# A change to a kernel

A Trainium2 kernel in raw Bass. Each change is traced through the code before it is run; then its result is given, and at the end why.

## The inputs

From the reference program:

~~~python
kernel_name = 'mk_decoder_preln_d1_seqx_r8_9f9217'
~~~

The reference program's inputs, by name, type and shape:

~~~text
x: float32 [128, 64, 128]
ctx_1024: float32 [128, 64, 128]
mask_Bx1xSxS2_bf0: bool [128, 1, 64, 64]
L0_attn_qkv_w: float32 [384, 128]
L0_attn_qkv_b: float32 [384]
L0_attn_out_w: float32 [128, 128]
L0_attn_out_b: float32 [128]
L0_xattn_wq_w: float32 [128, 128]
L0_xattn_wq_b: float32 [128]
L0_xattn_wk_w: float32 [128, 128]
L0_xattn_wk_b: float32 [128]
L0_xattn_wv_w: float32 [128, 128]
L0_xattn_wv_b: float32 [128]
L0_xattn_wo_w: float32 [128, 128]
L0_xattn_wo_b: float32 [128]
L0_xattn_ln_g: float32 [128]
L0_xattn_ln_b: float32 [128]
L0_ffn_centroids: float32 [8, 128]
L0_ffn_ln_g: float32 [8, 128]
L0_ffn_ln_b: float32 [8, 128]
L0_ffn_w1: float32 [8, 512, 128]
L0_ffn_b1: float32 [8, 512]
L0_ffn_w2: float32 [8, 128, 512]
L0_ffn_b2: float32 [8, 128]
~~~

## The kernel

This version passes the check below. Parts that the changes do not touch are left out, as marked.

~~~python
from contextlib import ExitStack
import numpy as np
import concourse.bass as bass
from concourse import mybir
FP32 = mybir.dt.float32
F32R = mybir.dt.float32r
BF16 = mybir.dt.bfloat16
I32 = mybir.dt.int32
U32 = mybir.dt.uint32
ALU = mybir.AluOpType
ACT = mybir.ActivationFunctionType
AX = mybir.AxisListType
P = 128
D = 128
H, HD = 16, 8
SQ = 64
J = 2
TG = J * P
E, F = 8, 512
FC = F // P
EPS = 1e-5
NEG = -1.0e30
RB = 12
ROW = 136
C_M, C_V, C_RS, C_A, C_R, C_C, C_AL, C_ID = range(D, D + 8)
class Steps:
    def __init__(self, sem, names, total):
        self.sem, self.names, self.next, self.total = sem, names.split(), 0, total
    def at(self, n, name):
# ... lines 30 to 32 left out
    def done(self, name):
        assert self.names[self.next] == name, (self.names[self.next], name)
        self.next = (self.next + 1) % len(self.names)
        return self.sem, 1
# ... lines 37 to 42 left out
    def done(self, name):
        return self.piece[name].done(name)
class Group:
    def __init__(self, c, it=None):
        self.c, self.it = c, it
        self.n = c if it is None else it * 2 + c
        self.half = c // 2 if it is None else it + c // 2
        self.par = c % 2
    def back(self, k):
        return Group(self.c - k, self.it)
# ... lines 53 to 55 left out
    def __init__(self, c, it=None, step=0):
        self.c, self.it, self.step = c, it, step
# ... lines 58 to 67 left out
def wait_for(eng, sem, v, alone=False):
    if not isinstance(v, int):
        eng.wait_ge(sem, v)
        if alone or eng.engine in (mybir.EngineType.Pool, mybir.EngineType.SP):
# ... lines 72 to 74 left out
def wait(eng, steps, n, name, alone=False):
    if isinstance(steps, Stage):
        steps = steps.piece[name]
    wait_for(eng, steps.sem, steps.at(n, name), alone)
def wait_dma(eng, sems, g, count=1):
    wait_for(eng, sems[g.par], (g.half + 1) * (16 * count))
def decoder_kernel(nc, x, ctx, mask, wself, wcross, bcol, brow, cent, w1t, lngb, b1c, w2t, b2r,
                   consts, negq, negk, padc, out):
    NB = x.shape[0]
    T = NB * SQ
    NT = T // P
    NG = NT // J
    CAP = T + P
    NBLK = NT + E - 1
# ... lines 89 to 97 left out
    with es:
        def sb(name, shape, dt=FP32):
            return es.enter_context(nc.sbuf_tensor(name, shape, dt))
        def two(name, shape, dt=FP32):
            return [sb(f"{name}_{i}", shape, dt) for i in range(2)]
# ... lines 103 to 109 stand in the diff
        bc = sb("bc", [P, 6])
        br = sb("br", [P, 6, D])
        BO, BO2, LNG, LNB = (br[:, i, :] for i in range(4))
# ... lines 113 to 119 left out
        cf = sb("cf", [P, 4 * SQ + D + P + 4 + 4 + E + NT + P + NBLK])
        o = 0
        rope = [cf[:, i * SQ:(i + 1) * SQ] for i in range(4)]
        o += 4 * SQ
        headmask = cf[:, o:o + D]
# ... lines 125 to 131 stand in the diff
        tokid = cf[:, o:o + NT]
        o += NT
        trif = cf[:, o:o + P]
        o += P
# ... lines 136 to 151 stand in the diff
        bo = sb("bo", [P, 2 * D + 3 * E], BF16)
        part = [sb(f"part{i}", [P, 4 * D + 3 * E], BF16) for i in range(3)]
        rest = [sb(f"rest{i}", [P, 4 * D + 3 * E]) for i in range(2)]
        half = sb("half", [P, 2 * J])
        headmask64 = sb("headmask64", [P, SQ])
# ... lines 157 to 168 left out
        xT = two("xT", [P, TG])
        t1 = two("t1_", [P, 2, TG])
        t2 = two("t2_", [P, 2, TG])
        t3 = two("t3_", [P, 2, TG])
        qk = two("qk", [P, 2, TG])
# ... lines 174 to 180 stand in the diff
        on = two("on", [P, J, 2, 8, HD])
        ont = two("ont", [P, J, 2, 2, 32])
        xr = two("xr", [P, J, D])
        cin = two("cin", [P, J, D])
        cxT = two("cxT", [P, TG])
        x1 = two("x1", [P, J, D])
# ... lines 187 to 251 left out
        quad = es.enter_context(nc.psum_tensor("quad", [P, 4, 512], FP32))
        side = es.enter_context(nc.psum_tensor("side", [P, 4, 512], FP32))
        bank = [quad[:, i, :] for i in range(4)] + [side[:, i, :] for i in range(4)]
        M = bank[0:2]
# ... lines 256 to 259 left out
        def stage_steps(name, pieces):
            return Stage(name, pieces, NG, sem)
        pe_f = stage_steps("pe_front", "xT | QK | V")
        pe_s = stage_steps("pe_scores_for_max", "s0 s1 s2 s3 | m")
        pe_a = stage_steps("pe_attention", "s0 s1 s2 s3 | p0 | p1")
# ... lines 265 to 271 stand in the diff
        dv_l = stage_steps("dve_norm_x", "b0 b1 a0 a1")
        dv_f = stage_steps("dve_front", "q1 q2 k1 k2 | sh")
        dv_s = stage_steps("dve_maxima", "m0 | m1")
        ac_s = stage_steps("act_maxima", "x")
        dv_a = stage_steps("dve_attention", "ot | rd | tr")
        dv_t = stage_steps("dve_cross", "x1 | b0 b1 a0 a1 | mt | y1")
        dv_r = stage_steps("dve_route", "w0 w1 | b0 b1 a0 a1 | ab | af | g | i0 i1 | f | o | al | rk | tot | pr | sl | si")
        po_l = stage_steps("pool_norm_x", "eps pow")
        po_f = stage_steps("pool_front", "qk | lo")
        po_a = stage_steps("pool_attention", "n0 n1")
        po_t = stage_steps("pool_cross", "eps neg pow mr | x1b | eps2 std pow2 | zg")
        po_r = stage_steps("pool_route", "eps eps2 pow | R mr | z")
# ... lines 284 to 289 stand in the diff
        d_rope = sem("dma_rotation")
        d_const = sem("dma_constants")
# ... lines 292 to 298 left out
        s_centre = sem("setup_centred_weights")
        s_tab = sem("block_table")
        s_part = sem("setup_output_bias")
        s_kv = sem("setup_key_value_bias")
# ... lines 303 to 308 stand in the diff
        s_zero = sem("setup_vector_zeros")
        s_pool = sem("setup_pool")
# ... lines 311 to 329 left out
        def stage(g, back, op, *args):
            if g.back(back).within(NG):
                op(g.back(back), *args)
        def rounds(one, count, early=None):
# ... lines 334 to 337 left out
        BANK = {
# ... lines 339 to 361 left out
        }
        MOVED = {"ranks": NG - 3, "projected": NG - 1, "attended": NG - 2, "x1_turned": NG - 2,
# ... lines 364 to 370 stand in the diff
        SETUP = bank[3]
        EARLY_AT = (NG - 4, NG - 1, NG, NG + 1, NG + 2, NG + 3)
        def first(eng, g, sem_, count):
            if g.n == 0:
                eng.wait_ge(sem_, count)
        @block.sync
        def _(sp):
            i1 = 4 * SQ + D + P
            def late_loads(i):
                if i == 0:
                    for dst, src in ((cf[:, i1:cf.shape[1]], consts[:, i1:cf.shape[1]]), (nqf[:, :], negq),
                                     (nkf[:, :], negk)):
                        sp.dma_start(dst, src).then_inc(d_const, 16)
                if i == 1:
                    for dst, src in ((br[:, :, :].rearrange("p a d -> p (a d)"), brow.partition_broadcast(P)),
# ... lines 386 to 388 left out
                        sp.dma_start(dst, src).then_inc(d_bias, 16)
# ... lines 390 to 394 left out
                if k == 0:
                    sp.dma_start(mk[:, :, :], m_rows).then_inc(d_mask, 16)
                    for dst, src in ((gb[:, :, :], lngb), (b1[:, :, :], b1c), (padt[:, :], padc)):
                        sp.dma_start(dst, src).then_inc(d_late, 16)
# ... lines 399 to 401 left out
                if 0 <= k < 2 * E:
                    part = slice(k // 2, k // 2 + 1)
                    if k % 2 == 0:
                        sp.dma_start(w1[:, part, :], w1t[:, part, :]).then_inc(d_weights, 16)
                    else:
                        sp.dma_start(w2[:, part, :, :], w2t[:, part, :, :]).then_inc(d_weights, 16)
            def load_x(g):
                wait(sp, ac_l, g.n - 2, "n")
# ... lines 410 to 412 left out
            def load_again(g):
                wait(sp, dv_t, g.n - 2, "x1")
                sp.dma_start(xr[g.par][:, :, :],
                             x_rows[bass.ds(g.n * TG, TG), :].rearrange("(j p) d -> p j d", j=J)
                             ).then_inc(d_xr[g.par], 16)
            def load_ctx(g):
                wait(sp, pe_t, g.n - 2, "cT")
# ... lines 420 to 427 stand in the diff
            sp.wait_ge(s_padt, 1)
            sp.dma_start(rows[E * CAP:E * CAP + P, :], padt[:, :]).then_inc(d_pad, 16)
            def fetch(b):
                if b.c >= RB:
                    wait_out(sp, b.on(4 - RB))
                wait_b(sp, "dve_yo", b.n - RB)
                at = nc.sync.value_load(bti[0:1, 1, bass.ds(b.n, 1)], min_val=0, max_val=E * CAP)
                sp.dma_start(rb[b.c % RB][:, :], rows[bass.ds(at, P), :]).then_inc(d_rb[b.c % RB], 16)
            sp.wait_ge(s_tab, 1)
            sp.wait_ge(d_s[0], 16 * J * ((GT + 1) // 2))
            sp.wait_ge(d_s[1], 16 * J * (GT // 2))
            for c in range(NB1 - 4):
                fetch(Block(c))
            sp.wait_ge(s_pads, 1)
            for e in range(E):
                at = nc.sync.value_load(pri[0:1, e:e + 1], min_val=0, max_val=(e + 1) * CAP - P)
                sp.dma_start(rows[bass.ds(at, P), :], padt[:, :]).then_inc(d_pad, 16)
            for c in range(NB1 - 4, NB1):
                fetch(Block(c))
            sp.wait_ge(d_pad, 16 * (E + 1))
            sp.wait_ge(s_tab, 2)
            sp.wait_ge(d_s[0], 16 * J * ((NG + 1) // 2))
            sp.wait_ge(d_s[1], 16 * J * (NG // 2))
# ... lines 451 to 455 left out
        def _(pe):
            mm, tr = nc.tensor.matmul, nc.tensor.transpose
# ... lines 458 to 517 left out
            def constants():
                pe.wait_ge(d_bias, 16 * N_BIAS)
                pe.wait_ge(s_masks, 1)
                to = SETUP
                mm(to[:, 0:D], bvx[:, :], WO, start=True, stop=True)
                mm(to[:, D:2 * D], mean_m[:, :], wc[:, 0, :], start=True, stop=True)
                mm(to[:, 2 * D:2 * D + E], mean_m[:, :], cT, start=True, stop=True).then_inc(s_pe, 1)
                setup["bank"] = to
            def x_turned(g):
                wait(pe, ac_l, g.n, "n")
                free(g, "x_turned")
                for j in range(J):
                    last = tr(BANK["x_turned"][:, j * P:(j + 1) * P], xn[g.par][:, j, :], identf)
                last.then_inc(*pe_f.done("xT"))
            def queries_keys(g):
# ... lines 533 to 539 stand in the diff
                    constants()
            def values(g):
                first(pe, g, s_centre, 1)
                wait(pe, ac_f, g.n, "xT")
                free(g, "values")
                for j in range(J):
                    last = mm(BANK["values"][:, j * D:(j + 1) * D], xT[g.par][:, j * P:(j + 1) * P], WV,
                              start=True, stop=True)
                last.then_inc(*pe_f.done("V"))
            def max_scores(g):
                first(pe, g, s_zero, 4)
# ... lines 551 to 560 stand in the diff
                        for r_ in range(4):
                            strip = slice(32 * r_, 32 * r_ + 32)
                            last = mm(quad[64 * b:64 * b + 64, r_, 256 * j:256 * j + 256],
                                      qk[g.par][strip, 0, own], ex[g.par][strip, :, 1, own],
                                      start=False, stop=j == J - 1, tile_position=(32 * r_, 64 * b))
                            if j == J - 1 and b == 1:
                                last.then_inc(*pe_s.done(f"s{r_}"))
            def max_rows(g):
                first(pe, g, s_zero, 4)
                wait(pe, ac_f, g.n, "hi")
# ... lines 571 to 588 stand in the diff
                        for r_ in range(4):
                            strip = slice(32 * r_, 32 * r_ + 32)
# ... lines 591 to 601 stand in the diff
                    wait(pe, ac_f, g.n, "V1")
                    free(g, "weighted")
                to = BANK["weighted"].rearrange("p (j a r q) -> p j a r q", j=J, a=2, r=4)
                for r_ in (2 * h_, 2 * h_ + 1):
                    for j in range(J):
                        for i in range(4):
                            last = mm(to[32 * i:32 * i + 32, j, :, r_, :], vau[g.par][:, j, 4 * r_ + i, :],
                                      prob[g.par][:, r_, (4 * j + i) * SQ:(4 * j + i + 1) * SQ],
                                      start=True, stop=True, tile_position=(0, 32 * i))
                last.then_inc(*pe_a.done(f"p{h_}"))
# ... lines 612 to 669 left out
            def values_keys(g):
# ... lines 671 to 673 left out
                for j in range(J):
                    for c in range(2):
                        strip = slice(64 * c, 64 * c + 64)
                        for b in range(2):
                            rows_ = slice(64 * b, 64 * b + 64)
                            last = mm(BANK[f"values_keys{b}"][strip, j * SQ:(j + 1) * SQ], kv2[g.par][rows_, j, 0, strip],
                                      kv2[g.par][rows_, j, 1, strip], start=True, stop=True,
                                      tile_position=(64 * b, 64 * c))
                last.then_inc(*pe_t.done("gram"))
            def attended(g):
# ... lines 684 to 686 left out
                for j in range(J):
                    for b in range(2):
                        own = slice((2 * j + b) * SQ, (2 * j + b + 1) * SQ)
                        for c in range(2):
                            strip = slice(64 * c, 64 * c + 64)
# ... lines 692 to 818 left out
                    ranks(g31)
        @block.scalar
# ... lines 821 to 837 stand in the diff
                for j in range(J):
                    last = act(xn[g.par][:, j, :], xin[g.par][:, j, :], ACT.Copy, scale=rs["L"][g.par][:, j:j + 1])
                last.then_inc(*ac_l.done("n"))
            def x_turned(g):
                wait(ac, pe_f, g.n - 2, "QK")
                wait(ac, pe_f, g.n - 2, "V")
                wait(ac, pe_f, g.n, "xT")
                cp(xT[g.par][:, :], BANK["x_turned"][:, 0:TG]).then_inc(*ac_f.done("xT"))
                if g.n == 1:
                    masks()
            def values(g):
                first(ac, g, s_pool, 2)
                wait(ac, pe_a, g.n - 2, "p1")
                wait(ac, pe_f, g.n, "V")
                for b in range(2):
                    cp(vau[g.par][64 * b:64 * b + 64, :, :, 16 * b:16 * b + HD],
# ... lines 854 to 883 stand in the diff
                act(prob[g.par][:, 2 * h_:2 * h_ + 2, :], quad[:, 2 * h_:2 * h_ + 2, :], ACT.Exp
                    ).then_inc(*ac_a.done(f"e{h_}"))
            def ctx_turned(g):
                wait(ac, pe_t, g.n - 2, "KV")
                wait(ac, pe_t, g.n, "cT")
                if g.n == CT:
                    cp(woT[:, :], BANK["ctx_turned"][:, TG:TG + P])
                    act(kr, BANK["ctx_turned"][:, TG + P:TG + P + 3 * E], ACT.Copy, scale=float(D)
                        ).then_inc(s_turn, 1)
                cp(cxT[g.par][:, :], BANK["ctx_turned"][:, 0:TG]).then_inc(*ac_t.done("cT"))
# ... lines 894 to 898 left out
            def norm_x1(g):
                wait(ac, pe_t, g.n - 2, "xT")
                wait(ac, dv_t, g.n - 2, "y1")
                wait(ac, po_t, g.n, "mr")
                for j in range(J):
                    last = act(xn1[g.par][:, j, 0:D], x1[g.par][:, j, :], ACT.Identity, scale=rs["T"][g.par][:, j:j + 1],
                               bias=mr[g.par][:, j:j + 1])
# ... lines 906 to 940 left out
            def turned(b, e):
                wait_b(ac, "pe_xT", b.n)
                act(xhT[b.c % 2][:, :], XT(b)[:, 0:P], ACT.Identity, scale=gb[:, 0, bass.ds(e, 1)],
                    bias=gb[:, 1, bass.ds(e, 1)]).then_inc(*ffn["act_xT"].done("act_xT"))
            def relu(b, e):
                u = b.c % 2
                wait_b(ac, "pe_h", b.n)
                for c in range(2):
                    last = act(hT[u][:, c, :], HT[u][0][:, c * P:(c + 1) * P], ACT.Relu,
                               bias=b1[:, bass.ds(e, 1), c])
# ... lines 951 to 959 left out
            def base(b):
# ... lines 961 to 963 left out
                act(bs[q][:, :], rb[q][:, 0:D], ACT.Identity, scale=rb[q][:, C_R:C_R + 1],
                    bias=rb[q][:, C_C:C_C + 1]).then_inc(*ffn["act_base"].done("act_base"))
            def first_two(b):
                ac.wait_ge(d_late, 16 * N_LATE)
                ac.wait_ge(d_weights, 16 * N_WEIGHTS)
# ... lines 969 to 973 left out
            def one(g):
# ... lines 975 to 984 left out
                stage(g, 2, cross_keys_values)
                stage(g, 4, cross_queries)
# ... lines 987 to 1000 stand in the diff
            g28, g29, g30, g31 = (Group(NG - k) for k in (4, 3, 2, 1))
            def step(b, e0, last):
# ... lines 1003 to 1046 left out
        def _(dv):
            v = nc.vector
            def stats(stage, g, src, dst, key, b, a):
                for j in range(J):
                    v.bn_stats(stat[key][g.par][:, j, :], src(j)).then_inc(*stage.done(f"{b}{j}"))
                for j in range(J):
                    wait(dv, stage, g.n, f"{b}{j}")
# ... lines 1054 to 1080 stand in the diff
                v.tensor_scalar(rank8[:, :], iota8, -1.0, float(E), ALU.mult, ALU.add)
                for c in range(2):
                    at = slice(64 * c, 64 * c + 64)
                    v.tensor_copy(headmask64[at, :], headmask[at, 64 * c:64 * c + 64])
                dv.wait_ge(s_pool, 2)
                for k in range(2):
                    v.memset(ohb[k][:, J, :], 0.0)
                    v.memset(xn1[k][:, :, D:D + 3 * E], 0.0)
                    for b in range(2):
                        last = v.memset(vau[k][64 * b:64 * b + 64, :, :, 16 * b + HD:16 * b + HD + 1], 1.0)
                last.then_inc(s_vec, 1)
            def in_parts(src, to, k, done, second):
                own = slice(k * 2 * D, k * 2 * D + src.shape[1])
                p0, p1, p2 = (part[i][:, own] for i in range(3))
                r1, r2 = (rest[i][:, own] for i in range(2))
                at = 1 if done is s_part else 0
                if not second:
                    v.tensor_copy(p0, src).then_inc(done, 1)
                    dv.wait_ge(done, at + 1)
                    v.tensor_tensor(r1, src, p0, ALU.subtract).then_inc(done, 1)
                    dv.wait_ge(done, at + 2)
                    v.tensor_copy(p1, r1).then_inc(done, 1)
                    v.tensor_scalar(to, p0, identf[:, 0:1], None, ALU.mult).then_inc(done, 1)
# ... lines 1104 to 1113 left out
            def centred():
# ... lines 1115 to 1123 left out
                v.tensor_tensor(cT, cT, from_[:, 2 * D:2 * D + E], ALU.subtract).then_inc(s_gain, 1)
# ... lines 1125 to 1131 left out
                v.tensor_scalar(gc[:, 0:E], cT, ln_c[:, 1:2], None, ALU.mult).then_inc(s_gain, 1)
                dv.wait_ge(s_gain, 2)
                v.tensor_scalar(kd[:, 0:E], gc[:, 0:E], ln_c[:, 0:1], None, ALU.mult).then_inc(s_gain, 1)
# ... lines 1135 to 1143 left out
            def stats_x(g):
                wait(dv, po_l, g.n - 2, "eps")
                wait_dma(dv, d_x, g)
                stats(dv_l, g, lambda j: xin[g.par][:, j, :], lambda j: mv["L"][g.par][:, j, :], "L", "b", "a")
# ... lines 1148 to 1158 stand in the diff
                    for k, buf in enumerate((t1, t2)):
                        v.scalar_tensor_tensor(
                            buf[g.par][:, i, :].rearrange("p (s t) -> p s t", t=SQ),
                            BANK["queries_keys"][:, i * TG:(i + 1) * TG].rearrange("p (s t) -> p s t", t=SQ),
                            bc[:, 2 * i:2 * i + 1], rope[2 * i + k].unsqueeze(1).broadcast_to((P, 2 * J, SQ)),
                            ALU.add, ALU.mult).then_inc(*dv_f.done(f"{name}{k + 1}"))
            def partners(g):
                wait(dv, po_f, g.n - 2, "qk")
# ... lines 1167 to 1173 stand in the diff
                wait(dv, ac_f, g.n - 2, "hi")
                wait(dv, po_f, g.n - 2, "lo")
                wait(dv, pe_s, g.n, f"s{2 * h_ + 1}")
                v.tensor_reduce(mx[g.par][:, 2 * h_:2 * h_ + 2, :],
                                quad[:, 2 * h_:2 * h_ + 2, :].rearrange("p r (h k) -> p r h k", k=SQ),
                                AX.X, ALU.max).then_inc(*dv_s.done(f"m{h_}"))
                if g.n == 0 and h_ == 1:
                    picks()
            def weighted_turned(g):
                wait(dv, po_a, g.n - 2, "n1")
                wait(dv, pe_a, g.n, "p1")
                v.transpose(ot[g.par][:, :, :, :, :].rearrange("p j x b t -> p (j x b t)"),
                            BANK["weighted"]).then_inc(*dv_a.done("ot"))
            def inverse(g):
                wait(dv, po_a, g.n - 2, "n1")
                wait(dv, dv_a, g.n, "ot")
                v.reciprocal(rd[g.par][:, :, :, :], ot[g.par][:, :, :, :, HD]).then_inc(*dv_a.done("rd"))
# ... lines 1191 to 1353 left out
            def early_table(k):
# ... lines 1355 to 1383 left out
                if k == 4:
# ... lines 1385 to 1389 left out
                    v.tensor_tensor(used[:, 1:E], least[:, 1:E], least[:, 0:E - 1], ALU.subtract).then_inc(s_early, 1)
                if k == 5:
                    dv.wait_ge(s_early, 12)
                    v.tensor_tensor(skip_e[:, :], used[:, 1:E + 1], used[:, 0:E], ALU.subtract).then_inc(s_early, 1)
                    v.tensor_scalar(used_0[:, :], used[:, 0:1], float(P), None, ALU.mult).then_inc(s_early, 1)
# ... lines 1395 to 1398 left out
            def setup(i):
# ... lines 1400 to 1402 left out
                if i == LOAD_AT + 4:
                    dv.wait_ge(d_late, 16 * N_LATE)
# ... lines 1405 to 1408 left out
                v.tensor_reduce(pen[:, :], mk[:, :, :], AX.X, ALU.max).then_inc(s_mask, 1)
                dv.wait_ge(s_mask, 1)
                v.tensor_scalar(pen[:, :], pen[:, :], -3.0e38, 1.0e38, ALU.mult, ALU.mult
# ... lines 1412 to 1417 stand in the diff
                g2, n2 = geb[:, NB1:NBLK, :], gnb[:, NB1:NBLK, :]
                if k == 0:
# ... lines 1420 to 1424 left out
                if k == 2:
                    dv.wait_ge(s_chain, 2)
                    v.tensor_tensor(nbf[:, :], ti[:, :], used[:, 0:E], ALU.subtract).then_inc(s_chain, 1)
                if k == 3:
                    dv.wait_ge(s_chain, 3)
                    v.tensor_tensor(below[:, :, :], upto[:, :, :], nbf[:, :].unsqueeze(1).broadcast_to((P, E, E)),
                                    ALU.mult).then_inc(s_chain, 1)
                    v.scalar_tensor_tensor(step_e[:, :], nbf[:, :], -float(P), skip_e[:, :], ALU.mult, ALU.add)
                if k == 4:
                    dv.wait_ge(s_chain, 4)
                    v.tensor_reduce(cum[:, :], below[:, :, :], AX.X, ALU.add).then_inc(s_chain, 1)
                if k == 5:
                    dv.wait_ge(s_chain, 5)
                    v.tensor_tensor(g2, blkno[:, 0:NB2].unsqueeze(2).broadcast_to(two_),
                                    cum[:, :].unsqueeze(1).broadcast_to(two_), ALU.is_ge).then_inc(s_chain, 1)
# ... lines 1440 to 1561 left out
        def _(po):
# ... lines 1563 to 1568 left out
            def std_x(g):
# ... lines 1570 to 1572 left out
                v.tensor_scalar(u[:, :], mv["L"][g.par][:, :, 1], EPS, None, ALU.add).then_inc(*po_l.done("eps"))
                wait(po, po_l, g.n, "eps")
                v.tensor_tensor(rs["L"][g.par][:, :], u[:, :], half[:, 0:J], ALU.pow).then_inc(*po_l.done("pow"))
# ... lines 1576 to 1582 stand in the diff
                v.tensor_tensor(qk[g.par][:, :, :], t1[g.par][:, :, :], t3[g.par][:, :, :], ALU.subtract
                                ).then_inc(*po_f.done("qk"))
# ... lines 1585 to 1592 stand in the diff
                for b in range(2):
                    v.tensor_tensor(on[g.par][:, :, b, :, :],
                                    ot[g.par][:, :, :, b, 0:HD],
                                    rd[g.par][:, :, :, b].unsqueeze(3).broadcast_to((P, J, 8, HD)), ALU.mult
                                    ).then_inc(*po_a.done(f"n{b}"))
            def std_x1(g):
                m, u, r_ = mv["T"][g.par], ve["T"][g.par], rs["T"][g.par]
# ... lines 1600 to 1604 left out
                v.tensor_scalar(ng[g.par][:, :], m[:, :, 0], -1.0, None, ALU.mult).then_inc(*po_t.done("neg"))
                wait(po, po_t, g.n, "eps")
                v.tensor_tensor(r_[:, :], u[:, :], half[:, 0:J], ALU.pow).then_inc(*po_t.done("pow"))
                wait(po, po_t, g.n, "pow")
                v.tensor_tensor(mr[g.par][:, :], ng[g.par][:, :], r_[:, :], ALU.mult).then_inc(*po_t.done("mr"))
            def offset_x1(g):
# ... lines 1611 to 1613 left out
                v.tensor_tensor(x1[g.par][:, :, :], x1[g.par][:, :, :],
                                LNB.unsqueeze(1).broadcast_to((P, J, D)), ALU.add).then_inc(*po_t.done("x1b"))
# ... lines 1616 to 1677 left out
            v.memset(half[:, :], -0.5)
            v.memset(mean_m[:, :], 1.0 / D)
# ... lines 1680 to 1685 stand in the diff
                number = rb[b.c % RB][:, C_ID:C_ID + 1].bitcast(I32)
                wait_b(po, "dve_yo", b.n)
# ... lines 1688 to 1740 left out
def _constants(nb):
# ... lines 1742 to 1748 left out
    scale = 1.0 / np.sqrt(np.float64(HD))
    dk = float(np.float32(np.sqrt(np.float16(HD))) + np.float32(1e-8))
    own = (p[:, None] // HD == p[None, :] // HD) / dk
    own4 = (p[:, None] % 32) // HD == np.arange(4)
    own4s = np.where(p[:, None] < 96, own4, p[:, None] % 4 == np.arange(4))
# ... lines 1754 to 1757 left out
    consts = np.concatenate([np.asarray(c, np.float32) for c in cols], axis=1)
# ... lines 1759 to 1761 left out
    earlier = np.arange(SQ)[None, :] < q[:, None]
# ... lines 1763 to 1766 left out
def kernel(x, ctx_1024, mask_Bx1xSxS2_bf0, L0_attn_qkv_w, L0_attn_qkv_b, L0_attn_out_w, L0_attn_out_b,
# ... lines 1768 to 1779 left out
    bcol = np.stack([bq, bq[partner], bk, bk[partner], a(L0_xattn_wq_b), bv], axis=1)
    brow = np.concatenate([a(L0_attn_out_b), a(L0_xattn_wo_b), a(L0_xattn_ln_g), a(L0_xattn_ln_b),
                           a(L0_xattn_wk_b), a(L0_xattn_wv_b)])
    consts, negq, negk, pad = _constants(x.shape[0])
# ... lines 1784 to 1802 left out
~~~

## The check

Each version is built for the chip and then run in the instruction-level simulator with its race detector on. The run must end, and the outputs must be finite and agree with the reference within bounds. A version can fail by a data race, a semaphore race, a deadlock, NaN or inf, wrong values, a read of memory that it has not written, or a refusal by the build. The simulator fills memory that was never written with NaN and refuses most reads of bytes that still belong to an earlier tile. The race detector takes semaphore waits and drains, with what follows from them, as order. Queue order serves between TensorE's matmuls and transposes, except in the row-tile case below; on another engine it does not order a compute instruction's write after an earlier compute instruction's read, whatever the distance. It also counts as data races, when nothing orders them, two engines on one PSUM bank and 32-partition quadrant, reads included; two matmuls from different row tiles of one tiling mode into one bank and quadrant; and two Pool instructions in which different Q7 cores both read or both write the same 16 partitions, the cores being counted from each operand's start partition. A wait on an engine's compute instruction covers its earlier compute instructions. Most reads of SBUF or PSUM bytes last written under another tensor's name are refused, padding included.

## Change 1, to the kernel above

~~~diff
--- before.py
+++ after.py
@@ -103,7 +103,7 @@
         def sem(name):
             return es.enter_context(nc.semaphore(name))
         ws = sb("ws", [P, 6, D])
-        WQ, WQR, WK, WKR, WV, WO = (ws[:, i, :] for i in range(6))
+        WQP, WKP, WV, WO = (ws[:, i, :] for i in (1, 3, 4, 5))
         wcx = sb("wcx", [P, 4 * D + E])
         wc = wcx[:, 0:4 * D].rearrange("p (i d) -> p i d", i=4)
         WOX = wcx[:, 3 * D:4 * D + E]
@@ -125,7 +125,6 @@
         o += D
         identf = cf[:, o:o + P]
         o += P
-        own4, own4s = cf[:, o:o + 4], cf[:, o + 4:o + 8]
         o += 8
         iota8 = cf[:, o:o + E]
         o += E
@@ -136,16 +135,17 @@
         blkno = cf[:, o:o + NBLK]
         nqf = sb("nqf", [P, SQ])
         nkf = sb("nkf", [P, SQ])
-        negq_b = sb("negq_b", [P, 512], BF16)
-        own16 = sb("own16", [P, 16])
-        own32 = sb("own32", [P, 2, 16])
-        own_i = sb("own_i", [P, 4])
-        own_r = sb("own_r", [P, 4])
+        own_s = sb("own_s", [P, 32])
+        sel = sb("sel", [P, 2, 4])
+        ends = sb("ends", [P, 2, 2])
+        late_k = sb("late_k", [P, 32], BF16)
+        early_q = sb("early_q", [P, 32], BF16)
+        row_q = sb("row_q", [P, 2, 2, SQ], BF16)
+        row_kk = sb("row_kk", [P, 2, 2, SQ], BF16)
         ii = sb("ii", [P, 2, SQ], BF16)
         wop = sb("wop", [P, D])
         pick = sb("pick", [P, 4, 2, SQ], BF16)
-        shift = two("shift", [P, J, 4, SQ], BF16)
-        ident_b = sb("ident_b", [P, P], BF16)
+        shift = two("shift", [P, J * SQ], BF16)
         tri_b = sb("tri_b", [P, P], BF16)
         ones_b = sb("ones_b", [P, P], BF16)
         bkv = sb("bkv", [P, 2 * D], BF16)
@@ -174,7 +174,7 @@
         ex = two("ex", [P, 4, 2, TG])
         vau = two("vau", [P, J, H, 32])
         mx = two("mx", [P, 4, J * 4])
-        mt = two("mt", [P, J, 2, 4, 4], BF16)
+        mt = two("mt", [P, J, 4, 32], BF16)
         prob = two("prob", [P, 4, 512])
         ot = two("ot", [P, J, 8, 2, 16])
         rd = two("rd", [P, J, 8, 2])
@@ -265,7 +265,7 @@
         pe_t = stage_steps("pe_cross", "cT | out | KV | xT | gram | Q2 | A | o2")
         pe_r = stage_steps("pe_route", "rank")
         ac_l = stage_steps("act_norm_x", "n")
-        ac_f = stage_steps("act_front", "xT | V0 V1 | x0 x1 x2 x3 | hi")
+        ac_f = stage_steps("act_front", "xT | V0 V1 | hi")
         ac_a = stage_steps("act_exp", "e0 | e1")
         ac_t = stage_steps("act_cross", "cT | kv | n | xT | Q2 | A | s0 s1")
         ac_r = stage_steps("act_route", "id | ea al1 | neg")
@@ -284,6 +284,7 @@
         d_x = [sem(f"dma_x{i}") for i in range(2)]
         d_xr = [sem(f"dma_x_again{i}") for i in range(2)]
         d_c = [sem(f"dma_ctx{i}") for i in range(2)]
+        d_by = [sem(f"dma_by_head{i}") for i in range(2)]
         d_s = [sem(f"dma_scatter{i}") for i in range(2)]
         d_ident = sem("dma_identity")
         d_wself = sem("dma_self_weights")
@@ -303,6 +304,7 @@
         s_mean = sem("setup_row_means")
         s_gain = sem("setup_routing_weights")
         s_turn = sem("setup_turned_weights")
+        s_clear = sem("setup_cleared_heads")
         s_masks = sem("setup_scalar_masks")
         s_pads = sem("pad_rows_known")
         s_padt = sem("pad_row_numbers")
@@ -364,7 +366,7 @@
                  "cross_queries": NG - 2, "cross_output": NG - 2}
         def at(use, g):
             return bank[1] if use in MOVED and g.n >= MOVED[use] else BANK[use]
-        N_CONST, N_BIAS, N_LATE, N_WEIGHTS = 3, 10, 4, 2 * E
+        N_CONST, N_BIAS, N_LATE, N_WEIGHTS, N_ROPE = 3, 10, 4, 2 * E, 10
         LOAD_AT, WEIGHTS_AT = 4, 10
         KV_READY, OUT_READY, KV_WHOLE, OUT_WHOLE = 8, 9, 3, 4
         CT = 2
@@ -420,8 +422,16 @@
                 sp.dma_start(cin[g.par][:, :, :],
                              c_rows[bass.ds(g.n * TG, TG), :].rearrange("(j p) d -> p j d", j=J)
                              ).then_inc(d_c[g.par], 16)
+            def by_head(g):
+                first(sp, g, s_clear, 2)
+                wait(sp, pe_s, g.n - 2, "s3")
+                wait(sp, pe_a, g.n - 2, "s3")
+                wait(sp, po_f, g.n, "qk")
+                for i in range(4):
+                    sp.dma_start(ex[g.par][i:P:4, i, :, :], qk[g.par][i:P:4, :, :]).then_inc(d_by[g.par], 16)
             def one(g):
                 stage(g, 2, load_ctx)
+                stage(g, 2, by_head)
                 stage(g, 3, load_again)
                 stage(g, 0, load_x)
             rounds(one, NG + 3, early=late_loads)
@@ -533,7 +543,7 @@
                 first(pe, g, s_centre, 1)
                 wait(pe, ac_f, g.n, "xT")
                 free(g, "queries_keys")
-                for i, w in enumerate((WQ, WK)):
+                for i, w in enumerate((WQP, WKP)):
                     last = mm(BANK["queries_keys"][:, i * TG:(i + 1) * TG], w, xT[g.par][:, :], start=True, stop=True)
                 last.then_inc(*pe_f.done("QK"))
                 if g.n == 1:
@@ -551,10 +561,14 @@
                 first(pe, g, s_masks, 1)
                 for r_ in range(4):
                     free(g, f"max_scores{r_}")
-                    half_ = slice(64 * (r_ % 2), 64 * (r_ % 2) + 64)
-                    mm(quad[:, r_, :], ii[half_, :, :].rearrange("p b k -> p (b k)"), negq_b[half_, :],
-                       start=True, stop=False, tile_position=(64 * (r_ % 2), 0))
-                wait(pe, ac_f, g.n, "x3")
+                for h_ in range(2):
+                    for r_ in range(4):
+                        strip = slice(32 * r_, 32 * r_ + 32)
+                        mm(quad[:, r_, :].rearrange("p (x k) -> p x k", k=SQ)[:, :, 32 * h_:32 * h_ + 32],
+                           row_q[strip, h_, :, :].rearrange("p b q -> p (b q)"),
+                           late_k[strip, :].unsqueeze(1).broadcast_to((32, 4 * J, 32)),
+                           start=h_ == 0, stop=False, tile_position=(32 * r_, 0))
+                wait_dma(pe, d_by, g, 4)
                 for j in range(J):
                     for b in range(2):
                         own = slice((2 * j + b) * SQ, (2 * j + b + 1) * SQ)
@@ -571,18 +585,15 @@
                 wait(pe, po_f, g.n, "lo")
                 free(g, "max_rows")
                 for j in range(J):
-                    for b in range(2):
-                        last = mm(BANK["max_rows"][64 + 32 * b:96 + 32 * b, j * SQ:(j + 1) * SQ],
-                                  mt[g.par][:, j, :, :, :].rearrange("p t r i -> p (t r i)"),
-                                  ident_b[:, 64 * b:64 * b + 64], start=True, stop=True,
-                                  tile_position=(0, 64 + 32 * b))
+                    last = mm(BANK["max_rows"][:, j * SQ:(j + 1) * SQ],
+                              mt[g.par][:, j, :, :].rearrange("p r c -> p (r c)"), ii[:, 0, :], start=True, stop=True)
                 last.then_inc(*pe_s.done("m"))
             def scores(g):
                 first(pe, g, s_vec, 1)
                 first(pe, g, s_masks, 1)
                 for r_ in range(4):
                     free(g, f"scores{r_}")
-                wait(pe, ac_f, g.n, "x3")
+                wait_dma(pe, d_by, g, 4)
                 for j in range(J):
                     for b in range(2):
                         own = slice((2 * j + b) * SQ, (2 * j + b + 1) * SQ)
@@ -591,11 +602,23 @@
                             mm(quad[64 * b:64 * b + 64, r_, 256 * j:256 * j + 256],
                                qk[g.par][strip, 1, own], ex[g.par][strip, :, 0, own],
                                start=j == 0, stop=False, tile_position=(32 * r_, 64 * b))
+                for h_ in range(2):
+                    for r_ in range(4):
+                        strip = slice(32 * r_, 32 * r_ + 32)
+                        mm(quad[:, r_, :].rearrange("p (x q) -> p x q", q=SQ)[:, :, 32 * h_:32 * h_ + 32],
+                           row_kk[strip, h_, :, :].rearrange("p b k -> p (b k)"),
+                           early_q[strip, :].unsqueeze(1).broadcast_to((32, 4 * J, 32)),
+                           start=False, stop=False, tile_position=(32 * r_, 0))
                 wait(pe, ac_s, g.n, "x")
-                for r_ in range(4):
-                    mm(quad[:, r_, :], pick[:, r_, :, :].rearrange("p b k -> p (b k)"),
-                       shift[g.par][:, :, :, :].rearrange("p j i q -> p (j i q)"), start=False, stop=True
-                       ).then_inc(*pe_a.done(f"s{r_}"))
+                for i in range(4):
+                    for r_ in range(4):
+                        strip = slice(32 * r_, 32 * r_ + 32)
+                        last = mm(quad[:, r_, :].rearrange("p (j i q) -> p j i q", j=J, i=4)[:, :, i, :],
+                                  pick[strip, i, :, :].rearrange("p b k -> p (b k)"),
+                                  shift[g.par][strip, :].rearrange("p (j q) -> p j q", j=J),
+                                  start=False, stop=i == 3, tile_position=(32 * r_, 0))
+                        if i == 3:
+                            last.then_inc(*pe_a.done(f"s{r_}"))
             def weighted(g, h_):
                 wait(pe, ac_a, g.n, f"e{h_}")
                 if h_ == 0:
@@ -821,17 +844,23 @@
         def _(ac):
             act, cp = nc.scalar.activation, nc.scalar.copy
             def masks():
-                ac.wait_ge(d_rope, 32)
+                ac.wait_ge(d_rope, 16 * N_ROPE)
                 cp(bvx[:, :], bc[:, 5:6].broadcast_to((P, P)))
-                cp(pick[0:64, :, :, :].rearrange("p c b k -> p (c b) k"),
-                   identf[0:64, 0:64].unsqueeze(1).broadcast_to((64, 8, SQ)))
+                ac.wait_ge(s_clear, 2)
+                ac.wait_ge(s_zero, 3)
+                for to, e in ((row_q, 1), (row_kk, 0)):
+                    for h_ in range(2):
+                        own = slice(32 * h_, 32 * h_ + 32)
+                        act(to[:, h_, :, own], own_s[:, :].unsqueeze(1).broadcast_to((P, 2, 32)), ACT.Copy,
+                            scale=ends[:, 0, e:e + 1])
+                    other = slice(32 - 32 * e, 64 - 32 * e)
+                    cp(to[:, e, :, other], own_s[:, 31 * e:31 * e + 1].unsqueeze(1).broadcast_to((P, 2, 32)))
                 ac.wait_ge(d_const, 16 * N_CONST)
-                for i in range(2):
-                    cp(shift[i][0:64, :, :, :].rearrange("p j i q -> p (j i) q"),
-                       nkf[0:64, :].unsqueeze(1).broadcast_to((64, 4 * J, SQ)))
-                cp(tri_b[:, :], trif)
-                cp(negq_b[:, :].rearrange("p (h k) -> p h k", k=SQ),
-                   nqf[:, :].unsqueeze(1).broadcast_to((P, 512 // SQ, SQ))).then_inc(s_masks, 1)
+                for r_ in range(4):
+                    strip, part_ = slice(32 * r_, 32 * r_ + 32), slice(32 * (r_ % 2), 32 * (r_ % 2) + 32)
+                    act(late_k[strip, :], nqf[strip, part_], ACT.Identity, bias=ends[strip, 1, 1:2])
+                    act(early_q[strip, :], nkf[strip, part_], ACT.Identity, bias=ends[strip, 1, 0:1])
+                cp(tri_b[:, :], trif).then_inc(s_masks, 1)
             def norm_x(g):
                 wait(ac, pe_f, g.n - 2, "xT")
                 wait(ac, po_l, g.n, "pow")
@@ -854,30 +883,20 @@
                        BANK["values"][64 * b:64 * b + 64, 0:TG].rearrange("p (j h d) -> p j h d", j=J, h=H)
                        ).then_inc(*ac_f.done(f"V{b}"))
             def max_by_head(g):
-                first(ac, g, s_zero, 5)
                 wait(ac, pe_a, g.n - 2, "s3")
                 wait(ac, pe_s, g.n, "m")
-                for i in range(4):
-                    last = act(shift[g.par][64:128, :, i, :],
-                               BANK["max_rows"][64:128, 0:J * SQ].rearrange("p (j q) -> p j q", j=J), ACT.Copy,
-                               scale=own_i[64:128, i:i + 1])
-                last.then_inc(*ac_s.done("x"))
-            def by_head(g, part_):
-                first(ac, g, d_const, 16 * N_CONST)
-                wait(ac, pe_s, g.n - 2, "s3")
-                wait(ac, pe_a, g.n - 2, "s3")
-                wait(ac, po_f, g.n, "qk")
-                for i in part_:
-                    act(ex[g.par][:, i, :, :].rearrange("p a t -> p (a t)"),
-                        qk[g.par][:, :, :].rearrange("p a t -> p (a t)"), ACT.Copy, scale=own4[:, i:i + 1]
-                        ).then_inc(*ac_f.done(f"x{i}"))
+                cp(shift[g.par][:, :], BANK["max_rows"][:, 0:J * SQ]).then_inc(*ac_s.done("x"))
             def max_high(g):
                 wait(ac, pe_s, g.n - 2, "m")
                 wait(ac, po_f, g.n - 2, "lo")
                 wait(ac, dv_s, g.n, "m0")
                 wait(ac, dv_s, g.n, "m1")
-                act(mt[g.par][:, :, 0, :, :], mx[g.par][:, :, :].rearrange("p r (j i) -> p j r i", i=4), ACT.Copy,
-                    scale=-1.0).then_inc(*ac_f.done("hi"))
+                first(ac, g, s_clear, 2)
+                for b in range(2):
+                    at = slice(64 * b, 64 * b + 64)
+                    last = act(mt[g.par][at, :, :, 8 * b:8 * b + 4],
+                               mx[g.par][at, :, :].rearrange("p r (j i) -> p j r i", i=4), ACT.Copy, scale=-1.0)
+                last.then_inc(*ac_f.done("hi"))
             def exp(g, h_):
                 wait(ac, pe_a, g.n - 2, f"p{h_}")
                 wait(ac, pe_a, g.n, f"s{2 * h_ + 1}")
@@ -987,14 +1006,17 @@
                 stage(g, 6, exp_affinity)
                 stage(g, 2, max_high)
                 stage(g, 0, ctx_turned)
-                stage(g, 1, by_head, (0, 1))
                 stage(g, 2, max_by_head)
-                stage(g, 1, by_head, (2, 3))
             i0, i1 = 4 * SQ + D, 4 * SQ + D + P
             ac.dma_start(ws[:, :, :], wself).then_inc(d_wself, 16)
             ac.dma_start(cf[:, i0:i1], consts[:, i0:i1]).then_inc(d_ident, 16)
-            ac.dma_start(cf[:, 0:i0], consts[:, 0:i0]).then_inc(d_rope, 16)
-            ac.dma_start(bc[:, :], bcol).then_inc(d_rope, 16)
+            for r_ in range(4):
+                own = slice(32 * r_, 32 * r_ + 32)
+                ac.dma_start(cf[own, 0:4 * SQ], consts[own, 0:4 * SQ].rearrange("(i m) c -> m i c", i=4)
+                             ).then_inc(d_rope, 16)
+                ac.dma_start(bc[own, 0:4], bcol[own, 0:4].rearrange("(i m) c -> m i c", i=4)).then_inc(d_rope, 16)
+            ac.dma_start(cf[:, 4 * SQ:i0], consts[:, 4 * SQ:i0]).then_inc(d_rope, 16)
+            ac.dma_start(bc[:, 4:6], bcol[:, 4:6]).then_inc(d_rope, 16)
             ac.wait_ge(s_pool, 1)
             act(ea1[0][:, 0:1], half[:, 0:1], ACT.Exp)
             rounds(one, NG + 2)
@@ -1054,27 +1076,22 @@
                     v.bn_aggr(dst(j), stat[key][g.par][:, j, :]).then_inc(*stage.done(f"{a}{j}"))
             def identities():
                 dv.wait_ge(d_ident, 16)
-                signed = identf.rearrange("p (a t c) -> p t c a", t=2, c=16)
-                for t_ in range(2):
-                    last = v.tensor_reduce(own32[:, t_, :], signed[:, t_, :, :], AX.X, ALU.add)
-                last.then_inc(s_zero, 1)
-                v.tensor_copy(ident_b[:, :], identf)
+                v.tensor_reduce(own_s[:, :], identf.rearrange("p (s c) -> p c s", c=32), AX.X, ALU.add
+                                ).then_inc(s_zero, 1)
                 dv.wait_ge(s_zero, 1)
-                v.tensor_tensor(own16[:, :], own32[:, 0, :], own32[:, 1, :], ALU.subtract).then_inc(s_zero, 1)
-                v.tensor_reduce(own_i[:, :], identf.rearrange("p (a i) -> p i a", i=4), AX.X, ALU.add)
-                dv.wait_ge(s_zero, 2)
-                v.tensor_reduce(own_r[:, :], own16[:, :].rearrange("p (r i) -> p r i", i=4), AX.X, ALU.add
+                pairs = own_s[:, 0:16].rearrange("p (b t i) -> p b t i", b=2, t=2)
+                v.tensor_tensor(sel[:, :, :], pairs[:, :, 0, :], pairs[:, :, 1, :], ALU.subtract
                                 ).then_inc(s_zero, 1)
+                v.tensor_scalar(ends[:, 0, :], own_s[:, 0:32:31], -1.0, 1.0, ALU.mult, ALU.add)
+                v.tensor_scalar(ends[:, 1, :], own_s[:, 0:32:31], NEG, None, ALU.mult).then_inc(s_zero, 1)
                 for h_ in range(2):
                     at = slice(64 * h_, 64 * h_ + 64)
                     last = v.tensor_copy(ii[at, :, :], identf[at, at].unsqueeze(1).broadcast_to((64, 2, SQ)))
                 last.then_inc(s_zero, 1)
             def picks():
-                v.memset(pick[64:128, :, :, :], 0.0).then_inc(s_zero, 1)
-                dv.wait_ge(s_zero, 5)
+                dv.wait_ge(s_zero, 2)
                 for b in range(2):
-                    at = slice(64 + 32 * b, 96 + 32 * b)
-                    v.tensor_copy(pick[at, :, b, :], own_r[at, :].unsqueeze(2).broadcast_to((32, 4, SQ)))
+                    v.tensor_copy(pick[:, :, b, :], sel[:, b, :].unsqueeze(2).broadcast_to((P, 4, SQ)))
                 dv.wait_ge(d_const, 16 * N_CONST)
                 v.tensor_scalar(cnt[:, :], iota8, float(CAP), None, ALU.mult)
                 v.tensor_copy(tok_i[:, :], tokid)
@@ -1148,11 +1165,14 @@
                 if g.n == 0:
                     identities()
                     dv.wait_ge(s_pe, 1)
-                    v.tensor_tensor(ws[:, 0:5:2, :], ws[:, 0:5:2, :],
-                                    M[0][:, 0:3 * D].rearrange("p (a d) -> p a d", d=D), ALU.subtract
-                                    ).then_inc(s_centre, 1)
+                    for i, w in enumerate((WQP, WKP)):
+                        v.tensor_tensor(w.rearrange("p (r m i) -> p r i m", r=4, i=4),
+                                        ws[:, 2 * i, :].rearrange("p (r i m) -> p r i m", r=4, i=4),
+                                        M[0][:, i * D:(i + 1) * D].rearrange("p (r i m) -> p r i m", r=4, i=4),
+                                        ALU.subtract)
+                    v.tensor_tensor(WV, WV, M[0][:, 2 * D:3 * D], ALU.subtract).then_inc(s_centre, 1)
             def rotate(g):
-                first(dv, g, d_rope, 32)
+                first(dv, g, d_rope, 16 * N_ROPE)
                 wait(dv, po_f, g.n - 2, "qk")
                 wait(dv, pe_f, g.n, "QK")
                 for i, name in enumerate("qk"):
@@ -1167,7 +1187,7 @@
                 wait(dv, dv_f, g.n, "k2")
                 v.stream_shuffle(t3[g.par][:, :, :].rearrange("p a t -> p (a t)"),
                                  t2[g.par][:, :, :].rearrange("p a t -> p (a t)"),
-                                 [p ^ (HD // 2) for p in range(32)]).then_inc(*dv_f.done("sh"))
+                                 [p ^ 16 for p in range(32)]).then_inc(*dv_f.done("sh"))
                 if g.n == 1:
                     centred()
             def row_max(g, h_):
@@ -1412,6 +1432,11 @@
                                 ).then_inc(s_mask, 1)
                 dv.wait_ge(s_mask, 2)
                 v.tensor_scalar(pen[:, :], pen[:, :], 0.0, 1.0, ALU.mult, ALU.add).then_inc(s_mask, 1)
+            for k in range(2):
+                v.memset(mt[k][:, :, :, :], 0.0)
+            v.memset(row_q[:, :, :, :], 0.0)
+            v.memset(row_kk[:, :, :, :], 0.0)
+            v.memset(ex[0][:, :, :, :], 0.0).then_inc(s_clear, 1)
             rounds(one, NG + 4, early=setup)
             def last_table(k):
                 two_ = (P, NB2, E)
@@ -1576,7 +1601,7 @@
                 if g.n == 1:
                     cleared()
             def rotated(g):
-                wait(po, ac_f, g.n - 2, "x3")
+                wait_dma(po, d_by, g.back(2), 4)
                 wait(po, pe_s, g.n - 2, "s3")
                 wait(po, pe_a, g.n - 2, "s3")
                 wait(po, dv_f, g.n, "sh")
@@ -1585,8 +1610,12 @@
             def max_low(g):
                 wait(po, pe_s, g.n - 2, "m")
                 wait(po, ac_f, g.n, "hi")
-                v.tensor_tensor(mt[g.par][:, :, 1, :, :], mx[g.par][:, :, :].rearrange("p r (j i) -> p j r i", i=4),
-                                mt[g.par][:, :, 0, :, :], ALU.add).then_inc(*po_f.done("lo"))
+                for b in range(2):
+                    at = slice(64 * b, 64 * b + 64)
+                    last = v.tensor_tensor(mt[g.par][at, :, :, 8 * b + 4:8 * b + 8],
+                                           mx[g.par][at, :, :].rearrange("p r (j i) -> p j r i", i=4),
+                                           mt[g.par][at, :, :, 8 * b:8 * b + 4], ALU.add)
+                last.then_inc(*po_f.done("lo"))
             def divide(g):
                 wait(po, dv_a, g.n - 2, "tr")
                 wait(po, dv_a, g.n, "rd")
@@ -1680,6 +1709,7 @@
             for k in range(2):
                 v.memset(sc[k][:, :, 2], 1.0)
             v.memset(ones_b[:, :], 1.0).then_inc(s_pool, 1)
+            v.memset(ex[1][:, :, :, :], 0.0).then_inc(s_clear, 1)
             po.wait_ge(s_pool, 1)
             rounds(one, NG + 3)
             def scatter(b):
~~~

### Trace

1. Hunks in order.
- Weights: `WQP`, `WKP` are `ws` slots 1 and 3; `own4` is removed.
- New tiles `own_s`, `sel`, `ends`, `late_k`, `early_q`, `row_q`, `row_kk`; `shift` becomes [P,128] and `mt` [P,J,4,32].
- `ac_f` loses x0..x3; `d_by`, `s_clear` and `N_ROPE` = 10 are new.
- SP `by_head`: four partition-strided DMAs `qk` to `ex`.
- PE: mask matmuls run as row tiles into `quad`; `max_rows` is one matmul per j; `scores` gains mask matmuls, and its pick matmuls now run as row tiles.
- ACT: `masks`, `max_by_head`, `max_high` rewritten; `by_head` removed; permuted DMAs into `cf` and `bc`.
- DVE: `identities`, `picks`, permuted centring, shuffle `p ^ 16`, memsets.
- Pool: `rotated` waits on `d_by`; `max_low` is split by halves; memset of `ex[1]`.

2. `d_rope`: 4×2 + 2 = 10 DMAs, and both waits are for 160, the full count. Source `(i m) c -> m i c` gives partition 4m+i of a strip the row 8i+m. The weights are written with out `(r m i)` from in `(r i m)`, the same map. The rotary partner m^4 becomes partition bit 16, matching `p ^ 16`. Head i of a strip lies on partitions ≡ i mod 4, which is what `ex[...][i:P:4, i]` selects. The permutation is consistent.

3. `d_by` counts. Group n adds 64 to `d_by[n%2]`; PE waits `(half+1)*64`: 64, 64, 128 for n = 0, 1, 2. Can group 2's increments meet the wait for 64? SP issues them after `wait(sp, pe_a, g.n - 2, "s3")`, which follows both PE waits of group 0. Pool `rotated(2)` waits 64 (`back(2)` has c=0, half 0), and SP's group 2 DMAs wait on `po_f` "qk" of group 2, which follows that wait. For n = 0, 1 half is −1 and the value 0; lines 72 to 74, which handle it, are left out. No ambiguity appears.

4. `ex` zeros. DVE clears `ex[0]`, Pool `ex[1]`, one `s_clear` increment each; every wait is for 2. `first(sp, g, s_clear, 2)` puts both memsets before the first DMA, and later DMAs are issued after it. The DVE increment sits on its last memset and covers `mt`, `row_q`, `row_kk`; ACT waits on it in `masks` and in `max_high`. These reads are closed.

5. Is the DMA operand legal? `ex[g.par][i:P:4, i]` steps four partitions in dim 0. The Trainium skill, SBUF — State Buffer, states the one-row step in dim 0 for compute engines. The Trainium skill, DMA: Bandwidth & Descriptors, warns only of partition steps in later dims, which these patterns do not have. On a dim 0 stride in a DMA the Trainium skill does not say; a refusal stays a risk.

6. `s_zero` new values: 1 after `own_s`, 2 after `sel`, 3 after `ends[:,1]`, 4 after `ii`. `sel` and `ends` read `own_s` after `dv.wait_ge(s_zero, 1)`. ACT waits 3, which covers `ends[:,0]`. `picks` waits 2 before reading `sel`. PE `first(pe, g, s_zero, 4)` covers `ii`. `pick` is written whole before the `s_vec` increment, and `scores` waits `s_vec` 1. The removed `first(ac, g, s_zero, 5)` guarded only `own_i`.

7. `masks` on ACT. For `row_q` (e=1) the loop writes [0,:,0:32] and [1,:,32:64], then `cp` writes [1,:,0:32]; [0,:,32:64] keeps the memset zero. For `row_kk` (e=0) `cp` writes [0,:,32:64]. The ranges are disjoint. `late_k`, `early_q` are written on all four strips after `d_const` 48, and `s_masks` on the last copy covers them.

8. Mask values. In `max_scores`, h=0, q<32: row c=q picks `late_k[q]`, with row 31 scaled to zero, right for q=31. For h=1, q<32 picks row 31, biased by NEG, so all keys 32..63 are masked. Strips 1 and 3 read `nqf` rows 32..63 and 96..127, columns 32..63, the same triangle if `negq` is causal modulo 64; `_constants` is partly left out. The `scores` side mirrors this with row 0. Sums of −1e30 stay finite.

9. Maxima path. `mt` columns 8b..8b+3 hold hi and 8b+4..8b+7 hold lo, on partitions 64b... Row (r,c) of `max_rows` is Σ_p mt[p,r,c]·ii[p,0,q], which selects the one batch half that is nonzero. `sel[c,b,i]` is +1 at c=8b+i and −1 at c=8b+4+i. hi = bf16(−mx), lo = mx+hi, so hi − lo ≈ −mx. Correct. Pool's two `max_low` halves use partitions 0..63 and 64..127 for every operand, so they share no 16 partitions. `max_rows` now writes partitions 0..127 of its bank instead of 64..127; `BANK` and `free` are left out.

10. PSUM flags in `max_scores`. h=0 has `start=True` per bank r over 128 partitions, writing columns 0..31 of each 64. h=1 has `start=False` on clear bits and overwrites; the score matmuls then accumulate. The Trainium skill, PSUM — Partial Sum Buffer, gives this behaviour. In `scores`, j=0 starts per (b, r) on its own two quadrants, and j=1 overwrites columns 256..511, as printed in unchanged lines.

11. Row tiles per bank. In `max_scores` bank r is written by the mask tile at (32r,0), 32×128, and by score tiles at (32r,64b), 32×64: always row 32r. The same holds for the mask and pick matmuls in `scores`. No bank of `quad` takes two row positions in these stages. The new `max_rows` matmul is a full 128-row tile. The other stages of the group rounds that use `quad` banks call `free`, whose lines are left out.

12. Removed waits. ACT `by_head` carried `d_const`, `pe_s` and `pe_a` s3 of n−2, and `po_f` qk. `masks` has its own `d_const` wait. `max_by_head` keeps `wait(ac, pe_a, g.n - 2, "s3")` before overwriting `shift`; "s3" is on the last pick matmul. Does Pool's write of `qk`(n) follow the DMA reads of n−2? `wait_dma(po, d_by, g.back(2), 4)` closes it. `max_high` keeps `pe_s` "m" and `po_f` "lo" of n−2.

13. Centring. DVE now writes `ws` slots 1, 3 and 4, where the old code wrote 0, 2, 4. The `wself` DMA filled them; DVE waits `s_pe` 1, from setup matmuls that produce `M[0]` in left-out lines. Slots 0 and 2 are now only read. `s_centre` sits on the `WV` instruction and covers both earlier writes, and `queries_keys` waits on it. All SBUF inputs start at partition 0, with one PSUM input each.

14. Cycle on SP? `by_head(n)` blocks SP in round n+2, after `load_ctx(n)` and before `load_again(n−1)` and `load_x(n+2)`. It needs `qk`(n), which rests on `load_x(n)` from two rounds earlier, and s3 of n−2, which rests on `by_head(n−2)`. A cycle needs an engine to consume something that SP loads behind `by_head(n)`, such as x(n+2) or xr(n−1), before producing `qk`(n) or s3 of n−2; the round orders of PE, DVE and Pool are left out. With NG+3 rounds, `by_head(NG−1)` falls in round NG+1, inside the loop.

15. Weighing. No printed line yields a certain fault. Remaining risks, in order met: refusal of the strided DMA or broadcast moving operand, a cycle through SP's new waits, a bank conflict on the widened `max_rows`. The riskiest new access is the DMA write into `ex`, closed by `wait(sp, pe_a, g.n - 2, "s3")` and `wait_dma(pe, d_by, g, 4)`. The forecast is a pass.

Verdict before the run: it passes the check (chance of passing: 62 in 100).

### Result

The version failed with a data race.

~~~text
RaceCondition: Serialization hazard (Pool instruction with Q7 core 0 reading SBUF partitions 64-79 then Pool instruction with Q7 core 4 reading SBUF partitions 64-79): the earlier instruction is Pool instruction #25 and engine Pool is only synchronized with Pool instructions through #23 when the current instruction issues; two Q7 cores both reading, or both writing, the same 16 SBUF partitions at the same time can corrupt data and hang the Pool engine (seen on trn2 hardware). Make the Pool engine wait for the earlier instruction's completion before it issues the current one.
Earlier instruction:
I-23368 :  PL TensorTensor out=[dt.bfloat16@mt_0_set+16396:[[256, 64], [32, 8], [1, 4]]] in=[dt.float32@mx_0_set+2048:[[32, 64], [4, 2], [8, 4], [1, 4]], dt.bfloat16@mt_0_set+16392:[[256, 64], [32, 8], [1, 4]]] op=AluOpType.add  update:S[pool_front_lo]++1
Current instruction:
I-23371 :  PL TensorScalarPtr wait:S[dve_norm_x_b0]>=16 out=[dt.float32@ve_L_1_set:[[2, 128], [1, 2]]] in=[dt.float32@mv_L_1_set+1:[[4, 128], [2, 2]], 0.00001] op0=AluOpType.add reverse0=False op1=AluOpType.bypass reverse1=False apply_transpose=False is_tensor_scalar_addr=False is_scalar_tensor_tensor=False is_tensor_tensor_scan=False negate_second_output=False  update:S[pool_norm_x_eps]++1
~~~

## Trying a fix

The message pairs two reads of SBUF partitions 64-79. The earlier, #25, is the `b = 1` half of `max_low`: its operands start at partition 64, so Q7 core 0 takes 64-79. The current one is the `eps` instruction of `std_x`, over 128 partitions, where core 4 takes 64-79. Pool has waited only through #23. The new `for b in range(2)` split of `max_low` set this off; the old instruction began at partition 0. The same hazard can arise in front of the upper half, against any unawaited full-height Pool instruction. A repair that keeps the split can await earlier Pool work before that half and the half itself after it. Joining the halves would put nonzero values where `mt` must stay zero, so waits at the split are the local cure.

~~~diff
--- before.py
+++ after.py
@@ -278,5 +278,5 @@
         dv_r = stage_steps("dve_route", "w0 w1 | b0 b1 a0 a1 | ab | af | g | i0 i1 | f | o | al | rk | tot | pr | sl | si")
         po_l = stage_steps("pool_norm_x", "eps pow")
-        po_f = stage_steps("pool_front", "qk | lo")
+        po_f = stage_steps("pool_front", "qk | l0 lo")
         po_a = stage_steps("pool_attention", "n0 n1")
         po_t = stage_steps("pool_cross", "eps neg pow mr | x1b | eps2 std pow2 | zg")
@@ -1613,8 +1613,9 @@
                 for b in range(2):
                     at = slice(64 * b, 64 * b + 64)
-                    last = v.tensor_tensor(mt[g.par][at, :, :, 8 * b + 4:8 * b + 8],
-                                           mx[g.par][at, :, :].rearrange("p r (j i) -> p j r i", i=4),
-                                           mt[g.par][at, :, :, 8 * b:8 * b + 4], ALU.add)
-                last.then_inc(*po_f.done("lo"))
+                    name = ("l0", "lo")[b]
+                    v.tensor_tensor(mt[g.par][at, :, :, 8 * b + 4:8 * b + 8],
+                                    mx[g.par][at, :, :].rearrange("p r (j i) -> p j r i", i=4),
+                                    mt[g.par][at, :, :, 8 * b:8 * b + 4], ALU.add).then_inc(*po_f.done(name))
+                    wait(po, po_f, g.n, name)
             def divide(g):
                 wait(po, dv_a, g.n - 2, "tr")
~~~

The wait on `l0` covers every earlier Pool compute instruction before the half at partition 64 issues, and the wait on `lo` covers that half before any later one. The piece now counts two per group; waits by name should follow, as they do for `eps pow`. Each wait rests only on an instruction already issued, so no cycle is added. The main risk is a later fault hidden so far: SP's new waits, the widened `max_rows` bank, or values. Chance of passing: 70 in 100.

The patched version passed the check.

The pass confirms the race with the upper half of `max_low` and that the renamed steps still count right, which rested on left-out lines; the patched version was not run on a chip. The two waits cure the fault and keep the whole change. They give up Pool's overlap between the halves and with its next instruction. No run tested the `l0` wait alone, so whether it is needed is not proven.

## Why change 1 failed

The check's rule decides: Q7 cores are counted from each operand's start partition, whatever tensor it belongs to. Before the change `max_low` ran on `[:, ...]` from partition 0, so it and its full-width neighbours gave every partition to the same core. The pattern can corrupt data and hang Pool, seen on trn2. The Trainium skill, GPSIMD Engine Reference, says consecutive Pool instructions are no barrier between cores. This kernel was not run on a chip.

The trace in hindsight. Step 9 went wrong: "Pool's two `max_low` halves use partitions 0..63 and 64..127 for every operand, so they share no 16 partitions." That holds for the two halves against each other, but the step stopped there. It never numbered the cores from the start partition and never compared a half with another Pool instruction, though the printed `std_x`, `rotated`, `divide` and `std_x1` all work at full width.

The increment `po_f.done("lo")` is waited on by PE in `max_rows`, by ACT in `max_high` and by DVE in `row_max`, and no printed Pool line of the failing version waits on it directly. That was enough to forecast a data race unless the next full-width Pool stage waits on that "lo" through other engines, as `divide` of the same group does; the order of Pool's stages is left out.

Step 15's "No printed line yields a certain fault" passed over this risk, and its choice of the `ex` DMA as the riskiest access was wrong. The patched version kept that DMA, SP's waits and the widened `max_rows`, and passed, so none of those risks was a second fault in the check.

To carry over. When a change gives a Pool instruction an operand that starts at a partition other than 0, number its cores from that start and compare with the Pool instructions on those partitions, whatever tensor they touch: the earlier ones not yet waited for, and the later ones up to the next wait that covers the offset instruction. The hazard is there when different cores both read, or both write, the same 16 partitions with no such wait or explicit Pool drain between.
